# A change to a kernel

A Trainium2 kernel in raw Bass. Each change is traced through the code before it is run; then its result is given, and at the end why.

## The inputs

From the reference program:

~~~python
kernel_name = 'mk_rec_standalone_d1_rec_r8_d56f49'
~~~

The reference program's inputs, by name, type and shape:

~~~text
r_feature_vals: float32 [1024, 39]
r_feature_ids: int32 [1024, 39]
L0_rec_emb: float32 [125000, 16]
L0_rec_bias_emb: float32 [125000, 1]
L0_rec_cin_W0: float32 [200, 1521]
L0_rec_cin_b0: float32 [200]
L0_rec_cin_W1: float32 [200, 3900]
L0_rec_cin_b1: float32 [200]
L0_rec_cin_W2: float32 [200, 3900]
L0_rec_cin_b2: float32 [200]
L0_rec_dnn_W0: float32 [400, 624]
L0_rec_dnn_b0: float32 [400]
L0_rec_dnn_W1: float32 [400, 400]
L0_rec_dnn_b1: float32 [400]
L0_rec_fc_W: float32 [1, 800]
L0_rec_fc_b: float32 [1]
~~~

## The kernel

This version passes the check below.

~~~python
from contextlib import ExitStack
import concourse.bass as bass
from concourse import mybir
P = 128
BATCH = 1024
FIELDS = 39
DIM = 16
VOCAB = 125000
EMB_COLS = DIM + 1
OUTS = 200
HID = 100
DNN = 400
TILES = BATCH // P
CHUNKS = TILES * DIM
SHIFTS = FIELDS // 2 + 1
PAIRS = SHIFTS * FIELDS
X_ROW = FIELDS + SHIFTS - 1
K_LAYER = [PAIRS, HID * FIELDS, HID * FIELDS]
KT = [-(-(k + 1) // P) for k in K_LAYER]
KT_ALL = sum(KT)
COL0 = [P * sum(KT[:n]) for n in range(3)]
QUARTER = 32
H_QUARTER = HID // 4
Q_COLS = QUARTER * KT[1]
GROUP = 4
GROUPS = [-(-k // GROUP) for k in KT]
RING = 4
PIECES = [1, 4, 4]
HSPLIT = [-(-(2 * GROUP * QUARTER * j) // FIELDS) for j in range(4)] + [H_QUARTER]
WHOLE = [None, 6, 3]
assert 4 * Q_COLS == P * KT[1] == P * KT[2] and H_QUARTER * FIELDS < Q_COLS
DENSE_K = [FIELDS * DIM, DNN]
ROWS = [[P] * k for k in KT] + [[min(P, k - t) for t in range(0, k, P)] for k in DENSE_K]
SIZE = [GROUP, GROUP, GROUP, 2, GROUP]
GROUPS += [-(-len(ROWS[job]) // SIZE[job]) for job in (3, 4)]
FIRST, SECOND = 3, 4
DKT = len(ROWS[FIRST]) + len(ROWS[SECOND])
STAGE = 1000
STAGES = 8
F32 = mybir.dt.float32
F32R = mybir.dt.float32r
I32 = mybir.dt.int32
ALU = mybir.AluOpType
ACT = mybir.ActivationFunctionType
AX_X = mybir.AxisListType.X
SPLIT_GROUPS = [GROUPS[0], GROUPS[1] - 1, GROUPS[2] - 1]
STEP = sum(SPLIT_GROUPS)
LAST = CHUNKS - 1
DENSE_STEP = GROUPS[FIRST] + GROUPS[SECOND]
CIN_GROUPS = STEP * CHUNKS
assert STEP % RING == 0 and DENSE_STEP % RING == 0
def first_group(i):
    return 2 * SPLIT_GROUPS[0] + SPLIT_GROUPS[1] + STEP * (i - 1)
def dense_group(i):
    return CIN_GROUPS + GROUPS[FIRST] + DENSE_STEP * (i - 1)
SLOT = first_group(1) % RING
DENSE_SLOT = dense_group(1) % RING
def groups_of(job, c):
    return [(job, c, q) for q in range(GROUPS[job])]
def whole(job, q):
    return job in (1, 2) and q == WHOLE[job]
def splits_in(groups):
    return sum(1 for job, c, q in groups if not whole(job, q))
def step_groups(i):
    l0, l1 = groups_of(0, i + 1), groups_of(1, i)
    return l0[:1] + l1[:3] + l0[1:] + l1[3:] + groups_of(2, i - 1)
L0_DONE = 4
L1_DONE = 9
def dense_groups(i):
    return groups_of(FIRST, i) + groups_of(SECOND, i - 1)
def group_tiles(job, q):
    return range(SIZE[job] * q, min(SIZE[job] * (q + 1), len(ROWS[job])))
def group_parts(job, q):
    parts = []
    for t in group_tiles(job, q):
        at = (t % SIZE[job]) * P
        if parts and parts[-1][0] == ROWS[job][t]:
            parts[-1] = (parts[-1][0], slice(parts[-1][1].start, at + P))
        else:
            parts.append((ROWS[job][t], slice(at, at + P)))
    return parts
def weights_at(layer, t):
    before = sum(KT[n] - (GROUP if WHOLE[n] is not None else 0) for n in range(layer))
    skipped = WHOLE[layer] is not None and t >= GROUP * (WHOLE[layer] + 1)
    return (before + t - (GROUP if skipped else 0)) * 2 * OUTS
def start_groups():
    return groups_of(0, 0) + groups_of(0, 1) + groups_of(1, 0)
def is_first(c):
    return isinstance(c, int) and c == 0
def tail_groups():
    return groups_of(1, LAST) + groups_of(2, LAST - 1) + groups_of(2, LAST) + groups_of(FIRST, 0) + dense_groups(1)
def rec_kernel(nc, x_store, vals, ids, table, w0_ab, w0_ba, w1, w2, d0, d0_b, d1, d1_b, fc_w, fc_b, out):
    with ExitStack() as ctx:
        def sb(name, shape, dt):
            return ctx.enter_context(nc.sbuf_tensor(name, shape, dt))
        def sem(name):
            return ctx.enter_context(nc.semaphore(name))
        W = sb("W", [P, weights_at(2, KT[2])], F32R)
        w_whole = sb("w_whole", [P, 2, GROUP, OUTS], F32)
        x_whole = sb("x_whole", [P, 2, GROUP * P], F32)
        prods = sb("prods", [P, KT_ALL * P], F32)
        xhi = sb("xhi", [P, RING, GROUP * P], F32R)
        xlo = sb("xlo", [P, RING, GROUP * P], F32R)
        xin = sb("xin", [P, 2 * DIM * X_ROW], F32)
        xq = sb("xq", [P, 2, 4, DIM * FIELDS], F32)
        raw = sb("raw", [P, FIELDS * EMB_COLS], F32)
        val = sb("val", [P, TILES * FIELDS], F32)
        idi = sb("idi", [P, TILES * FIELDS], I32)
        idf = sb("idf", [P, TILES * FIELDS], F32)
        neg = sb("neg", [P, TILES * FIELDS], F32)
        idx = sb("idx", [P, FIELDS], I32)
        fbias = sb("fbias", [P, TILES * FIELDS], F32)
        ident = sb("ident", [P, P], F32)
        fcw = sb("fcw", [P, 2 * OUTS + DNN], F32)
        fcb = sb("fcb", [P, 1], F32)
        acc_lo = sb("acc_lo", [P, 3, OUTS], F32)
        acc_sum = sb("acc_sum", [P, 3, OUTS], F32)
        hq = [sb("h1q", [P, 4, H_QUARTER], F32), sb("h2q", [P, 4, H_QUARTER], F32)]
        spent = sb("spent", [P, 3, OUTS], F32)
        part = sb("part", [P, 3 * CHUNKS], F32)
        dense_part = sb("dense_part", [P, TILES], F32)
        sums = sb("sums", [P, 4 * TILES], F32)
        total = sb("total", [P, 3 * TILES], F32)
        score = sb("score", [P, TILES], F32)
        n0, n1 = len(ROWS[FIRST]) * DNN, len(ROWS[SECOND]) * DNN
        raw_d0 = prods[:, 0:n0].rearrange("p (k o) -> p k o", o=DNN)
        raw_d1 = prods[:, n0:n0 + n1].rearrange("p (k o) -> p k o", o=DNN)
        dense_bias = prods[:, n0 + n1:n0 + n1 + 2 * DNN]
        dense_w = W[:, 0:DKT * 2 * DNN].rearrange("p (k two o) -> p k two o", two=2, o=DNN)
        assert n0 + n1 + 2 * DNN <= COL0[2] and DKT * 2 * DNN <= weights_at(2, 0)
        dense_x = raw[:, 0:DENSE_K[0]]
        at = COL0[2]
        dense_sum = [prods[:, at:at + DNN], prods[:, at + DNN:at + 2 * DNN]]
        dense_h = prods[:, at + 2 * DNN:at + 3 * DNN]
        dense_spent = prods[:, at + 3 * DNN:at + 4 * DNN]
        def quartered_products(layer):
            return prods[:, COL0[layer]:COL0[layer] + 4 * Q_COLS].rearrange("p (q c) -> p q c", q=4)
        turn = [ctx.enter_context(nc.psum_tensor(f"turn{r}", [P, GROUP * P], F32)) for r in range(RING)]
        acc = [ctx.enter_context(nc.psum_tensor(f"acc{n}", [P, 512], F32)) for n in range(3)]
        s_small = sem("small_loaded")
        s_wwhole = sem("whole_weights_loaded")
        s_fc = sem("fc_loaded")
        s_stage = [sem(f"staged{n}") for n in range(STAGES)]
        s_wsum = sem("w0_summed")
        s_whi = sem("weights_high")
        s_wlo = sem("weights_low")
        s_pad = sem("pads_set")
        s_ident = sem("ident_set")
        s_ids = sem("ids_step")
        s_mark = sem("pool_waited")
        s_idx = sem("idx_copied")
        s_gather = sem("rows_gathered")
        s_xin = sem("inputs_scaled")
        s_xstore = sem("inputs_stored")
        s_xq = sem("inputs_quartered")
        s_prod = [sem(f"products{n}") for n in range(3)]
        s_turn = [sem(f"turned{n}") for n in range(5)]
        s_xhi = sem("x_high")
        s_xlo = sem("x_low")
        s_mm = sem("split_group_multiplied")
        s_mmw = [None, sem("whole_group1_multiplied"), sem("whole_group2_multiplied")]
        s_acclo = [sem(f"acc_low_copied{n}") for n in range(3)]
        s_acc = [sem(f"acc_summed{n}") for n in range(5)]
        s_hq = [sem("h1_quartered"), sem("h2_quartered")]
        s_dot = [sem(f"fc_dotted{n}") for n in range(3)]
        s_draw = sem("dense_raw_loaded")
        s_dwhi = sem("dense_weights_high")
        s_dwlo = sem("dense_weights_low")
        s_dx = sem("dense_x_copied")
        s_dh = sem("dense_hidden")
        s_ddot = sem("dense_dotted")
        s_fin = sem("final_step")
        s_out = sem("output_stored")
        block = ctx.enter_context(nc.Block())
        per = STAGE // OUTS
        pieces = []
        for layer, src in ((0, w0_ab), (1, w1), (2, w2)):
            for t0, t1 in ([(0, KT[0])] if layer == 0 else
                           [(0, GROUP * WHOLE[layer]), (GROUP * (WHOLE[layer] + 1), KT[layer])]):
                for t in range(t0, t1, per):
                    n = min(per, t1 - t)
                    pieces.append((src, t, weights_at(layer, t), n, "first" if layer == 0 else "whole"))
                    if layer == 0:
                        pieces.append((w0_ba, t, weights_at(layer, t), n, "second"))
        splits = [i for i, p in enumerate(pieces) if p[4] != "first"]
        def staged(i):
            return prods[:, STAGE * (i % STAGES):STAGE * (i % STAGES) + pieces[i][3] * OUTS]
        def splits_before_reuse(i):
            old = i - STAGES + (pieces[i - STAGES][4] == "first")
            return sum(1 for k in splits if k <= old)
        def split_source(i):
            return staged(i - 1 if pieces[i][4] == "second" else i).rearrange("p (k o) -> p k o", o=OUTS)
        def weight_half(i, half):
            _, _, at, n, _ = pieces[i]
            return W[:, at:at + n * 2 * OUTS].rearrange("p (k two o) -> p k two o", two=2, o=OUTS)[:, :, half, :]
        @block.sync
        def _(sp):
            sp.dma_start(idi[:], ids.rearrange("(p t) m -> p (t m)", p=P)).then_inc(s_small, 16)
            sp.dma_start(val[:], vals.rearrange("(p t) m -> p (t m)", p=P)).then_inc(s_small, 16)
            for i, (src, t, at, n, kind) in enumerate(pieces):
                if i >= STAGES:
                    sp.wait_ge(s_wlo, splits_before_reuse(i))
                sp.dma_start(staged(i).rearrange("p (k o) -> p k o", k=n),
                             src[:, t:t + n, :]).then_inc(s_stage[i % STAGES], 16)
            for n, src in ((1, w1), (2, w2)):
                sp.dma_start(w_whole[:, n - 1, :, :],
                             src[:, GROUP * WHOLE[n]:GROUP * (WHOLE[n] + 1), :]).then_inc(s_wwhole, 16)
            sp.dma_start(fcw[:], fc_w.partition_broadcast(P)).then_inc(s_fc, 16)
            sp.dma_start(fcb[:], fc_b.partition_broadcast(P)).then_inc(s_fc, 16)
            def quarter_inputs(tile, reuse):
                sp.wait_ge(s_xin, 3 * tile + 3)
                if reuse:
                    sp.wait_ge(s_prod[2], (tile - 1) * (PIECES[2] * DIM))
                sp.dma_start(x_store[bass.ds(tile * P, P), :].rearrange("p (d m) -> p d m", m=FIELDS),
                             xin[:, bass.ds((tile % 2) * (DIM * X_ROW), DIM * X_ROW)].rearrange(
                                 "p (d x) -> p d x", x=X_ROW)[:, :, 0:FIELDS]).then_inc(s_xstore, 16)
                sp.wait_ge(s_xstore, 16 * tile + 16)
                for i in range(4):
                    sp.dma_start(xq[QUARTER * i:QUARTER * (i + 1), bass.ds(tile % 2, 1), :, :].squeeze(1),
                                 x_store[bass.ds(tile * P, P), :].rearrange(
                                     "(q s) x -> s q x", q=4)).then_inc(s_xq, 16)
            quarter_inputs(0, False)
            quarter_inputs(1, False)
            with sp.Fori(2, TILES) as tile:
                quarter_inputs(tile, True)
            sp.wait_ge(s_turn[0], GROUPS[0] * CHUNKS)
            sp.wait_ge(s_turn[1], GROUPS[1] * CHUNKS)
            sp.dma_start(raw_d0, d0).then_inc(s_draw, 16)
            sp.dma_start(raw_d1, d1).then_inc(s_draw, 16)
            sp.dma_start(dense_bias[:, 0:DNN], d0_b.partition_broadcast(P)).then_inc(s_draw, 16)
            sp.dma_start(dense_bias[:, DNN:2 * DNN], d1_b.partition_broadcast(P)).then_inc(s_draw, 16)
            def load_dense(tile):
                sp.dma_start(dense_x, x_store[bass.ds(tile * P, P), :]).then_inc(s_dx, 16)
            load_dense(0)
            with sp.Fori(1, TILES) as tile:
                sp.wait_ge(s_turn[FIRST], GROUPS[FIRST] * tile)
                load_dense(tile)
            sp.wait_ge(s_fin, 6)
            sp.dma_start(out.rearrange("(p t) -> p t", p=P), score[:]).then_inc(s_out, 16)
            sp.wait_ge(s_out, 16)
        @block.gpsimd
        def _(pool):
            def waited():
                pool.sem_inc(s_mark, 1)
            def copy_idx(tile):
                nc.gpsimd.tensor_copy(idx[:], idi[:, bass.ds(tile * FIELDS, FIELDS)]).then_inc(s_idx, 1)
                pool.wait_ge(s_idx, tile + 1)
                waited()
            def gather(m):
                nc.gpsimd.indirect_dma_start(
                    out=raw[:, m * EMB_COLS:(m + 1) * EMB_COLS], out_offset=None, in_=table,
                    in_offset=bass.IndirectOffsetOnAxis(ap=idx[:, m:m + 1], axis=0)).then_inc(s_gather, 16)
            def scale(tile):
                pool.wait_ge(s_gather, tile * (16 * FIELDS) + 16 * FIELDS)
                waited()
                rows = raw[:].rearrange("p (m d) -> p d m", d=EMB_COLS)
                v = val[:, bass.ds(tile * FIELDS, FIELDS)]
                x = xin[:, bass.ds((tile % 2) * (DIM * X_ROW), DIM * X_ROW)].rearrange("p (d x) -> p d x", x=X_ROW)
                more = X_ROW - FIELDS
                nc.gpsimd.tensor_tensor(x[:, :, 0:FIELDS], rows[:, 0:DIM, :],
                                        v.unsqueeze(1).broadcast_to([P, DIM, FIELDS]), ALU.mult).then_inc(s_xin, 1)
                nc.gpsimd.tensor_tensor(x[:, :, FIELDS:X_ROW], rows[:, 0:DIM, 0:more],
                                        v[:, 0:more].unsqueeze(1).broadcast_to([P, DIM, more]),
                                        ALU.mult).then_inc(s_xin, 1)
                nc.gpsimd.tensor_tensor(fbias[:, bass.ds(tile * FIELDS, FIELDS)], rows[:, DIM, :], v,
                                        ALU.mult).then_inc(s_xin, 1)
                pool.wait_ge(s_xin, 3 * tile + 3)
                waited()
            def product0(c, tile, d, reuse):
                if reuse:
                    pool.wait_ge(s_turn[0], GROUPS[0] * c)
                    waited()
                x = xin[:, bass.ds((tile % 2) * (DIM * X_ROW) + d * X_ROW, X_ROW)]
                wrapped = bass.AP(tensor=x.tensor, offset=x.offset, ap=[list(x.ap[0]), [1, SHIFTS], [1, FIELDS]])
                nc.gpsimd.tensor_tensor(
                    prods[:, 0:PAIRS].rearrange("p (s a) -> p s a", a=FIELDS),
                    x[:, 0:FIELDS].unsqueeze(1).broadcast_to([P, SHIFTS, FIELDS]), wrapped,
                    ALU.mult).then_inc(s_prod[0], 1)
            def product(layer, c, tile, d, reuse):
                pool.wait_ge(s_hq[layer - 1], 4 * c + 4)
                waited()
                out = quartered_products(layer)
                x = xq[:].rearrange("p t q x -> p (t q) x")
                x = x[:, bass.ds((tile % 2) * 4, 4), bass.ds(d * FIELDS, FIELDS)]
                for j in range(PIECES[layer]):
                    a, b = HSPLIT[j], HSPLIT[j + 1]
                    if reuse:
                        last = min(2 * j + 3, GROUPS[layer])
                        pool.wait_ge(s_turn[layer], GROUPS[layer] * (c - 1) + last)
                        waited()
                    nc.gpsimd.tensor_tensor(
                        out[:, :, a * FIELDS:b * FIELDS].rearrange("p q (h m) -> p q h m", m=FIELDS),
                        hq[layer - 1][:, :, a:b].unsqueeze(3).broadcast_to([P, 4, b - a, FIELDS]),
                        x.unsqueeze(2).broadcast_to([P, 4, b - a, FIELDS]), ALU.mult).then_inc(s_prod[layer], 1)
            def step(k, m):
                def chunk(m):
                    return k * DIM + m, k + m // DIM, m % DIM
                product0(*chunk(m + 1), True)
                product(1, *chunk(m), True)
                product(2, *chunk(m - 1), True)
            SCALE_AT = 12
            nc.gpsimd.memset(ident[:], 0.0).then_inc(s_ident, 1)
            pool.wait_ge(s_ident, 1)
            nc.gpsimd.affine_select(out=ident[:], in_=ident[:], compare_op=ALU.not_equal, fill=1.0, base=0,
                                    pattern=[[-1, P]], channel_multiplier=1).then_inc(s_ident, 1)
            pool.wait_ge(s_ids, 4)
            copy_idx(0)
            for m in range(FIELDS):
                gather(m)
            pool.wait_ge(s_small, 32)
            scale(0)
            pool.wait_ge(s_pad, 1)
            product0(0, 0, 0, False)
            product0(1, 0, 1, True)
            pool.wait_ge(s_xq, 64)
            product(1, 0, 0, 0, False)
            product0(2, 0, 2, True)
            product(1, 1, 0, 1, True)
            product(2, 0, 0, 0, False)
            with pool.Fori(0, TILES - 1) as k:
                copy_idx(k + 1)
                for j in range(DIM):
                    for m in range(FIELDS):
                        if m * SCALE_AT // FIELDS == j:
                            gather(m)
                    if j == SCALE_AT:
                        pool.wait_ge(s_xq, 64 * k + 64)
                        scale(k + 1)
                    if j == 14:
                        pool.wait_ge(s_xq, 64 * k + 128)
                    step(k, j + 2)
            with pool.Fori(2, DIM - 1) as d:
                t = TILES - 1
                product0(d + (t * DIM + 1), t, d + 1, True)
                product(1, d + t * DIM, t, d, True)
                product(2, d + (t * DIM - 1), t, d - 1, True)
            product(1, LAST, TILES - 1, DIM - 1, True)
            product(2, LAST - 1, TILES - 1, DIM - 2, True)
            product(2, LAST, TILES - 1, DIM - 1, True)
        @block.tensor
        def _(pe):
            def turn_group(n, slot, job, c, q):
                if not (isinstance(n, int) and n < RING):
                    pe.wait_ge(s_xlo, n - (RING - 1))
                if job == 0:
                    pe.wait_ge(s_prod[0], c + 1)
                elif job == FIRST:
                    pe.wait_ge(s_dx, 16 * c + 16)
                else:
                    pe.wait_ge(s_dh, c + 1)
                src = prods if job == 0 else dense_x if job == FIRST else dense_h
                for t in group_tiles(job, q):
                    rows, at = ROWS[job][t], (t % SIZE[job]) * P
                    mm = pe.transpose(turn[slot][0:rows, at:at + P], src[:, t * P:t * P + rows], ident[:])
                mm.then_inc(s_turn[job], 1)
            def multiply_group(n, slot, job, c, q):
                if whole(job, q):
                    pe.wait_ge(s_turn[job], GROUPS[job] * c + (q + 1))
                else:
                    pe.wait_ge(s_xlo, n + 1)
                bank = acc[job] if job < 3 else acc[job - 3]
                first, last = q == 0, q == GROUPS[job] - 1
                if first and not is_first(c):
                    pe.wait_ge(s_acc[job], c)
                elif first and job >= 3:
                    pe.wait_ge(s_acc[job - 3], CHUNKS)
                    pe.wait_ge(s_dwlo, 2)
                tiles = group_tiles(job, q)
                for t in tiles:
                    start, end = first and t == tiles[0], last and t == tiles[-1]
                    rows, at = ROWS[job][t], (t % SIZE[job]) * P
                    if whole(job, q):
                        mm = pe.matmul(bank[:, 0:OUTS], x_whole[:, job - 1, at:at + P],
                                       w_whole[:, job - 1, t % GROUP, :], start=False, stop=False,
                                       skip_group_check=True)
                        continue
                    hi, lo = xhi[0:rows, slot, at:at + P], xlo[0:rows, slot, at:at + P]
                    if job < 3:
                        w = W[:, weights_at(job, t):weights_at(job, t) + 2 * OUTS]
                        pe.matmul(bank[:, 0:2 * OUTS], hi, w, start=start, stop=end, skip_group_check=True)
                        mm = pe.matmul(bank[:, 0:OUTS], lo, w[:, 0:OUTS], start=False, stop=end,
                                       skip_group_check=True)
                    else:
                        k = t if job == FIRST else len(ROWS[FIRST]) + t
                        whi, wlo = dense_w[0:rows, k, 0, :], dense_w[0:rows, k, 1, :]
                        pe.matmul(bank[:, 0:DNN], hi, whi, start=start, stop=False)
                        pe.matmul(bank[:, 0:DNN], hi, wlo, start=False, stop=False)
                        mm = pe.matmul(bank[:, 0:DNN], lo, whi, start=False, stop=end)
                mm.then_inc(s_mmw[job] if whole(job, q) else s_mm, 1)
            def run(n0, slot0, groups, ahead, fresh=False):
                following = groups + ahead
                def turn_ahead(g):
                    if g < len(following) and following[g][0] not in (1, 2):
                        before = splits_in(following[:g])
                        turn_group(n0 + before, (slot0 + before) % RING, *following[g])
                if fresh:
                    for g in range(2):
                        turn_ahead(g)
                for g in range(len(groups)):
                    turn_ahead(g + 2)
                    before = splits_in(groups[:g])
                    multiply_group(n0 + before, (slot0 + before) % RING, *groups[g])
            pe.wait_ge(s_ident, 2)
            pe.wait_ge(s_pad, 1)
            pe.wait_ge(s_wwhole, 32)
            run(0, 0, start_groups(), step_groups(1)[:2], fresh=True)
            run(first_group(1), SLOT, step_groups(1), step_groups(2)[:2])
            with pe.Fori(2, LAST - 1) as i:
                run(first_group(i), SLOT, step_groups(i), step_groups(i + 1)[:2])
            run(first_group(LAST - 1), SLOT, step_groups(LAST - 1), tail_groups()[:2])
            run(first_group(LAST), SLOT, tail_groups(), dense_groups(2)[:2])
            with pe.Fori(2, TILES - 1) as i:
                run(dense_group(i), DENSE_SLOT, dense_groups(i), dense_groups(i + 1)[:2])
            run(dense_group(TILES - 1), DENSE_SLOT, dense_groups(TILES - 1), [])
            run(dense_group(TILES), DENSE_SLOT, groups_of(SECOND, TILES - 1), [], fresh=True)
        @block.scalar
        def _(act):
            for s, i in enumerate(splits):
                if pieces[i][4] == "second":
                    act.wait_ge(s_wsum, s + 1)
                else:
                    act.wait_ge(s_stage[i % STAGES], 16 * (i // STAGES + 1))
                nc.scalar.activation(weight_half(i, 0), split_source(i), ACT.Copy).then_inc(s_whi, 1)
            def high(n, slot, job, c, q):
                act.wait_ge(s_turn[job], GROUPS[job] * c + (q + 1))
                if not (isinstance(n, int) and n < RING):
                    act.wait_ge(s_mm, n - (RING - 1))
                for rows, cols in group_parts(job, q):
                    op = nc.scalar.activation(xhi[0:rows, slot, cols], turn[slot][0:rows, cols], ACT.Copy)
                op.then_inc(s_xhi, 1)
            def low_copy(layer, c, n_last):
                act.wait_ge(s_mm, n_last + 1)
                if not is_first(c):
                    act.wait_ge(s_acc[layer], c)
                nc.scalar.activation(acc_lo[:, layer, :], acc[layer][:, OUTS:2 * OUTS],
                                     ACT.Copy).then_inc(s_acclo[layer], 1)
            def quarter(layer, c, i):
                act.wait_ge(s_acc[layer], c + 1)
                if not is_first(c):
                    act.wait_ge(s_prod[layer + 1], PIECES[layer + 1] * c)
                for q in range(4):
                    op = nc.scalar.activation(
                        hq[layer][QUARTER * i:QUARTER * (i + 1), q, :],
                        acc_sum[QUARTER * q:QUARTER * (q + 1), layer, H_QUARTER * i:H_QUARTER * (i + 1)], ACT.Relu)
                op.then_inc(s_hq[layer], 1)
            def dense_relu(tile):
                act.wait_ge(s_acc[FIRST], tile + 1)
                if not is_first(tile):
                    act.wait_ge(s_turn[SECOND], tile)
                nc.scalar.activation(dense_h, dense_sum[0], ACT.Relu).then_inc(s_dh, 1)
            def dense_split(n, src, k0):
                act.wait_ge(s_draw, 64)
                act.wait_ge(s_mm, first_group(LAST) + SPLIT_GROUPS[1])
                nc.scalar.activation(dense_w[:, k0:k0 + n, 0, :], src, ACT.Copy).then_inc(s_dwhi, 1)
            def run(n0, slot0, groups, then):
                for g in range(len(groups)):
                    if not whole(groups[g][0], groups[g][2]):
                        before = splits_in(groups[:g])
                        high(n0 + before, (slot0 + before) % RING, *groups[g])
                    for what in then.get(g, ()):
                        what()
            run(0, 0, start_groups(), {
                1: [lambda: low_copy(0, 0, 1)] + [lambda i=i: quarter(0, 0, i) for i in range(4)],
                5: [lambda: low_copy(0, 1, 3)],
                11: [lambda i=i: quarter(0, 1, i) for i in range(4)]})
            def step(i, n, second=False):
                groups = step_groups(i)
                then = {g: [] for g in range(len(groups))}
                if second:
                    then[1] += [lambda: low_copy(1, i - 1, n - 1)]
                    then[2] += [lambda k=k: quarter(1, i - 1, k) for k in range(4)]
                else:
                    then[1] += [lambda: low_copy(2, i - 2, n - 1)]
                then[L0_DONE + 2] += [lambda: low_copy(0, i + 1, n + splits_in(groups[:L0_DONE]))]
                for k in range(4):
                    then[L0_DONE + 3 + k // 2] += [lambda k=k: quarter(0, i + 1, k)]
                    then[L1_DONE + 5 + k // 2] += [lambda k=k: quarter(1, i, k)]
                then[L1_DONE + 2] += [lambda: low_copy(1, i, n + splits_in(groups[:L1_DONE]))]
                run(n, SLOT, groups, then)
            step(1, first_group(1), second=True)
            with act.Fori(2, LAST - 1) as i:
                step(i, first_group(i))
            step(LAST - 1, first_group(LAST - 1))
            n = first_group(LAST)
            tail = tail_groups()
            def last_number(g):
                return n + splits_in(tail[:g])
            run(n, SLOT, tail, {
                1: [lambda: low_copy(2, LAST - 2, n - 1)],
                9: [lambda: low_copy(1, LAST, last_number(7))],
                11: [lambda: quarter(1, LAST, 0), lambda: quarter(1, LAST, 1)],
                12: [lambda: quarter(1, LAST, 2), lambda: quarter(1, LAST, 3)],
                17: [lambda: low_copy(2, LAST - 1, last_number(15))],
                18: [lambda: dense_split(len(ROWS[FIRST]), raw_d0, 0)],
                20: [lambda: dense_split(len(ROWS[SECOND]), raw_d1, len(ROWS[FIRST]))],
                25: [lambda: low_copy(2, LAST, last_number(23))],
                28: [lambda: dense_relu(0)]})
            with act.Fori(2, TILES - 1) as i:
                run(dense_group(i), DENSE_SLOT, dense_groups(i), {0: [lambda: dense_relu(i - 1)]})
            run(dense_group(TILES - 1), DENSE_SLOT, dense_groups(TILES - 1), {0: [lambda: dense_relu(TILES - 2)]})
            dense_relu(TILES - 1)
            run(dense_group(TILES), DENSE_SLOT, groups_of(SECOND, TILES - 1), {})
        @block.vector
        def _(dve):
            dve.wait_ge(s_small, 32)
            nc.vector.tensor_copy(idf[:], idi[:]).then_inc(s_ids, 1)
            dve.wait_ge(s_ids, 1)
            nc.vector.tensor_scalar(neg[:], idf[:], 0.0, float(VOCAB), ALU.is_lt, ALU.mult).then_inc(s_ids, 1)
            dve.wait_ge(s_ids, 2)
            nc.vector.tensor_tensor(idf[:], idf[:], neg[:], ALU.add).then_inc(s_ids, 1)
            dve.wait_ge(s_ids, 3)
            nc.vector.tensor_scalar(idi[:], idf[:], 0.0, float(VOCAB - 1), ALU.max, ALU.min).then_inc(s_ids, 1)
            for s, i in enumerate(splits):
                if pieces[i][4] == "second":
                    for k in (i - 1, i):
                        dve.wait_ge(s_stage[k % STAGES], 16 * (k // STAGES + 1))
                    nc.vector.tensor_tensor(staged(i - 1), staged(i - 1), staged(i), ALU.add).then_inc(s_wsum, 1)
                dve.wait_ge(s_whi, s + 1)
                nc.vector.tensor_tensor(weight_half(i, 1), split_source(i), weight_half(i, 0).bitcast(F32),
                                        ALU.subtract).then_inc(s_wlo, 1)
            dve.wait_ge(s_wlo, len(splits))
            for layer in range(3):
                if layer == 0:
                    nc.vector.memset(prods[:, PAIRS:PAIRS + 1], 1.0)
                    nc.vector.memset(prods[:, PAIRS + 1:KT[0] * P], 0.0)
                else:
                    pad, one = quartered_products(layer), H_QUARTER * FIELDS
                    nc.vector.memset(pad[:, :, one:one + 1], 1.0)
                    last = nc.vector.memset(pad[:, :, one + 1:Q_COLS], 0.0)
            last.then_inc(s_pad, 1)
            dve.wait_ge(s_fc, 32)
            def turn_group(n, slot, layer, c, q):
                dve.wait_ge(s_prod[layer], PIECES[layer] * c + (q // 2 + 1))
                tiles = len(group_tiles(layer, q))
                if whole(layer, q):
                    if not is_first(c):
                        dve.wait_ge(s_mmw[layer], c)
                    place = x_whole[:, layer - 1, 0:tiles * P]
                else:
                    dve.wait_ge(s_xlo, n - (RING - 1))
                    place = turn[slot][:, 0:tiles * P]
                at = group_tiles(layer, q)[0] * QUARTER
                src = quartered_products(layer)[:, :, at:at + tiles * QUARTER]
                nc.vector.transpose(place.rearrange("p (t q s) -> p t q s", q=4, s=QUARTER),
                                    src.rearrange("p q (t k) -> p t q k", k=QUARTER)).then_inc(s_turn[layer], 1)
            def low(n, slot, job, c, q):
                dve.wait_ge(s_xhi, n + 1)
                for rows, cols in group_parts(job, q):
                    op = nc.vector.tensor_tensor(xlo[0:rows, slot, cols], turn[slot][0:rows, cols],
                                                 xhi[0:rows, slot, cols].bitcast(F32), ALU.subtract)
                op.then_inc(s_xlo, 1)
            def add(layer, c):
                dve.wait_ge(s_acclo[layer], c + 1)
                if not is_first(c):
                    dve.wait_ge(s_dot[layer], c)
                    if layer < 2:
                        dve.wait_ge(s_hq[layer], 4 * c)
                nc.vector.tensor_tensor(acc_sum[:, layer, :], acc[layer][:, 0:OUTS], acc_lo[:, layer, :],
                                        ALU.add).then_inc(s_acc[layer], 1)
            def dot(layer, c):
                o, f, n = ((HID, 0, HID), (HID, HID, HID), (0, 2 * HID, OUTS))[layer]
                dve.wait_ge(s_acc[layer], c + 1)
                nc.vector.scalar_tensor_tensor(
                    out=spent[:, layer, 0:n], in0=acc_sum[:, layer, o:o + n], scalar=0.0, in1=fcw[:, f:f + n],
                    op0=ALU.max, op1=ALU.mult,
                    accum_out=part[:, bass.ds(c + layer * CHUNKS, 1)]).then_inc(s_dot[layer], 1)
            def dense_add(layer, tile):
                last = dense_group(tile) + 2 if layer == 0 else dense_group(tile + 1) + 3
                if layer == 0 and is_first(tile):
                    last = CIN_GROUPS + 2
                dve.wait_ge(s_mm, last + 1)
                if not is_first(tile):
                    if layer == 0:
                        dve.wait_ge(s_dh, tile)
                    else:
                        dve.wait_ge(s_ddot, tile)
                nc.vector.tensor_tensor(dense_sum[layer], acc[layer][:, 0:DNN],
                                        dense_bias[:, layer * DNN:(layer + 1) * DNN],
                                        ALU.add).then_inc(s_acc[FIRST + layer], 1)
            def dense_dot(tile):
                dve.wait_ge(s_acc[SECOND], tile + 1)
                nc.vector.scalar_tensor_tensor(
                    out=dense_spent, in0=dense_sum[1], scalar=0.0, in1=fcw[:, 2 * OUTS:2 * OUTS + DNN],
                    op0=ALU.max, op1=ALU.mult,
                    accum_out=dense_part[:, bass.ds(tile, 1)]).then_inc(s_ddot, 1)
            def dense_split(s, n, src, k0):
                dve.wait_ge(s_dwhi, s + 1)
                nc.vector.tensor_tensor(dense_w[:, k0:k0 + n, 1, :], src, dense_w[:, k0:k0 + n, 0, :].bitcast(F32),
                                        ALU.subtract).then_inc(s_dwlo, 1)
            def run(n0, slot0, groups, then, ahead=()):
                following = groups + list(ahead)
                for g in range(len(groups)):
                    if g + 2 < len(following) and following[g + 2][0] in (1, 2):
                        before = splits_in(following[:g + 2])
                        turn_group(n0 + before, (slot0 + before) % RING, *following[g + 2])
                    if not whole(groups[g][0], groups[g][2]):
                        before = splits_in(groups[:g])
                        low(n0 + before, (slot0 + before) % RING, *groups[g])
                    for what in then.get(g, ()):
                        what()
            run(0, 0, start_groups(), {
                1: [lambda: add(0, 0), lambda: dot(0, 0)],
                5: [lambda: add(0, 1), lambda: dot(0, 1)]}, step_groups(1)[:2])
            def step(i, n, second=False, last=False):
                ahead = tail_groups()[:2] if last else step_groups(i + 1)[:2]
                run(n, SLOT, step_groups(i), {
                    1: [(lambda: add(1, i - 1)) if second else (lambda: add(2, i - 2))],
                    2: [(lambda: dot(1, i - 1)) if second else (lambda: dot(2, i - 2))],
                    L0_DONE + 2: [lambda: add(0, i + 1)],
                    L0_DONE + 3: [lambda: dot(0, i + 1)],
                    L1_DONE + 2: [lambda: add(1, i)],
                    L1_DONE + 3: [lambda: dot(1, i)]}, ahead)
            step(1, first_group(1), second=True)
            with dve.Fori(2, LAST - 1) as i:
                step(i, first_group(i))
            step(LAST - 1, first_group(LAST - 1), last=True)
            run(first_group(LAST), SLOT, tail_groups(), {
                1: [lambda: add(2, LAST - 2)],
                2: [lambda: dot(2, LAST - 2)],
                9: [lambda: add(1, LAST)],
                10: [lambda: dot(1, LAST)],
                17: [lambda: add(2, LAST - 1)],
                18: [lambda: dot(2, LAST - 1), lambda: dense_split(0, len(ROWS[FIRST]), raw_d0, 0)],
                20: [lambda: dense_split(1, len(ROWS[SECOND]), raw_d1, len(ROWS[FIRST]))],
                25: [lambda: add(2, LAST)],
                26: [lambda: dot(2, LAST)],
                28: [lambda: dense_add(0, 0)]})
            def dense_step(i):
                run(dense_group(i), DENSE_SLOT, dense_groups(i), {
                    0: [lambda: dense_add(0, i - 1)],
                    1: [lambda: dense_add(1, i - 2), lambda: dense_dot(i - 2)]})
            with dve.Fori(2, TILES - 1) as i:
                dense_step(i)
            dense_step(TILES - 1)
            dense_add(0, TILES - 1)
            dense_add(1, TILES - 2)
            dense_dot(TILES - 2)
            run(dense_group(TILES), DENSE_SLOT, groups_of(SECOND, TILES - 1), {})
            n = dense_group(TILES)
            dve.wait_ge(s_mm, n + 1)
            dve.wait_ge(s_ddot, TILES - 1)
            nc.vector.tensor_tensor(dense_sum[1], acc[1][:, 0:DNN], dense_bias[:, DNN:2 * DNN],
                                    ALU.add).then_inc(s_acc[SECOND], 1)
            dense_dot(TILES - 1)
            for layer in range(3):
                dve.wait_ge(s_dot[layer], CHUNKS)
            dve.wait_ge(s_xin, 3 * TILES)
            nc.vector.tensor_reduce(sums[:, 0:3 * TILES], part[:].rearrange("p (n d) -> p n d", d=DIM),
                                    AX_X, ALU.add).then_inc(s_fin, 1)
            nc.vector.tensor_reduce(sums[:, 3 * TILES:4 * TILES], fbias[:].rearrange("p (t m) -> p t m", m=FIELDS),
                                    AX_X, ALU.add).then_inc(s_fin, 1)
            dve.wait_ge(s_fin, 2)
            T = TILES
            nc.vector.tensor_tensor(total[:, 0:T], sums[:, 0:T], sums[:, T:2 * T], ALU.add).then_inc(s_fin, 1)
            nc.vector.tensor_tensor(total[:, T:2 * T], sums[:, 2 * T:3 * T], sums[:, 3 * T:4 * T],
                                    ALU.add).then_inc(s_fin, 1)
            dve.wait_ge(s_fin, 4)
            nc.vector.tensor_tensor(total[:, 2 * T:3 * T], total[:, 0:T], total[:, T:2 * T], ALU.add).then_inc(s_fin, 1)
            dve.wait_ge(s_fin, 5)
            dve.wait_ge(s_ddot, TILES)
            nc.vector.scalar_tensor_tensor(out=score[:], in0=total[:, 2 * T:3 * T], scalar=fcb[:, 0:1],
                                           in1=dense_part[:], op0=ALU.add, op1=ALU.add).then_inc(s_fin, 1)
def kernel(**inputs):
    import numpy as np
    import concourse.bacc as bacc
    from concourse.bass_utils import run_bass_kernel_spmd
    a = {k: np.asarray(v) for k, v in inputs.items()}
    def rows_to_tiles(rows, tiles):
        full = np.zeros((tiles * P, rows.shape[1]), np.float32)
        full[:rows.shape[0]] = rows
        return np.ascontiguousarray(full.reshape(tiles, P, -1).transpose(1, 0, 2))
    w0 = a["L0_rec_cin_W0"]
    field = np.arange(FIELDS)
    left = np.tile(field, SHIFTS)
    right = (left + np.repeat(np.arange(SHIFTS), FIELDS)) % FIELDS
    ab = np.concatenate([w0[:, left * FIELDS + right].T, a["L0_rec_cin_b0"][None]])
    ba = np.zeros((PAIRS, OUTS), np.float32)
    ba[FIELDS:] = w0[:, right[FIELDS:] * FIELDS + left[FIELDS:]].T
    def quartered_rows(n):
        used = H_QUARTER * FIELDS
        full = np.zeros((4, Q_COLS, OUTS), np.float32)
        full[:, :used] = a[f"L0_rec_cin_W{n}"].T.reshape(4, used, OUTS)
        full[0, used] = a[f"L0_rec_cin_b{n}"]
        return np.ascontiguousarray(
            full.reshape(4, KT[n], QUARTER, OUTS).transpose(0, 2, 1, 3).reshape(P, KT[n], OUTS))
    d0 = a["L0_rec_dnn_W0"].reshape(DNN, FIELDS, DIM).transpose(2, 1, 0).reshape(DIM * FIELDS, DNN)
    arrays = {
        "vals": a["r_feature_vals"],
        "ids": a["r_feature_ids"],
        "table": np.concatenate([a["L0_rec_emb"], a["L0_rec_bias_emb"]], axis=1),
        "w0_ab": rows_to_tiles(ab, KT[0]),
        "w0_ba": rows_to_tiles(ba, KT[0]),
        "w1": quartered_rows(1),
        "w2": quartered_rows(2),
        "d0": rows_to_tiles(d0, len(ROWS[FIRST])),
        "d0_b": a["L0_rec_dnn_b0"],
        "d1": rows_to_tiles(a["L0_rec_dnn_W1"].T, len(ROWS[SECOND])),
        "d1_b": a["L0_rec_dnn_b1"],
        "fc_w": a["L0_rec_fc_W"].reshape(-1),
        "fc_b": a["L0_rec_fc_b"],
    }
    nc = bacc.Bacc("TRN2", target_bir_lowering=False, num_devices=1)
    args = [nc.dram_tensor(n, v.shape, mybir.dt.from_np(v.dtype), kind="ExternalInput").ap()
            for n, v in arrays.items()]
    args.append(nc.dram_tensor("scores", (BATCH,), F32, kind="ExternalOutput").ap())
    x_store = nc.dram_tensor("x_store", (BATCH, DIM * FIELDS), F32, kind="Internal").ap()
    rec_kernel(nc, x_store, *args)
    r = run_bass_kernel_spmd(nc, [{n: np.ascontiguousarray(v) for n, v in arrays.items()}], core_ids=[0])
    return r.results[0]["scores"]
~~~

## The check

Each version is built for the chip and then run in the instruction-level simulator with its race detector on. The run must end, and the outputs must be finite and agree with the reference within bounds. A version can fail by a data race, a semaphore race, a deadlock, NaN or inf, wrong values, a read of memory that it has not written, or a refusal by the build. The simulator fills memory that was never written with NaN and refuses most reads of bytes that still belong to an earlier tile. The race detector takes semaphore waits and drains, with what follows from them, as order. Queue order serves between TensorE's matmuls and transposes, except in the row-tile case below; on another engine it does not order a compute instruction's write after an earlier compute instruction's read, whatever the distance. It also counts as data races, when nothing orders them, two engines on one PSUM bank and 32-partition quadrant, reads included; two matmuls from different row tiles of one tiling mode into one bank and quadrant; and two Pool instructions in which different Q7 cores both read or both write the same 16 partitions, the cores being counted from each operand's start partition. A wait on an engine's compute instruction covers its earlier compute instructions. Most reads of SBUF or PSUM bytes last written under another tensor's name are refused, padding included.

## Change 1, to the kernel above

~~~diff
--- before.py
+++ after.py
@@ -66,6 +66,7 @@
     return l0[:1] + l1[:3] + l0[1:] + l1[3:] + groups_of(2, i - 1)
 L0_DONE = 4
 L1_DONE = 9
+LOW_AT = 1
 def dense_groups(i):
     return groups_of(FIRST, i) + groups_of(SECOND, i - 1)
 def group_tiles(job, q):
@@ -113,8 +114,8 @@
         ident = sb("ident", [P, P], F32)
         fcw = sb("fcw", [P, 2 * OUTS + DNN], F32)
         fcb = sb("fcb", [P, 1], F32)
-        acc_lo = sb("acc_lo", [P, 3, OUTS], F32)
-        acc_sum = sb("acc_sum", [P, 3, OUTS], F32)
+        ident_r = sb("ident_r", [P, P], F32R)
+        acc_lo = sb("acc_lo", [P, 3, OUTS], F32R)
         hq = [sb("h1q", [P, 4, H_QUARTER], F32), sb("h2q", [P, 4, H_QUARTER], F32)]
         spent = sb("spent", [P, 3, OUTS], F32)
         part = sb("part", [P, 3 * CHUNKS], F32)
@@ -146,6 +147,7 @@
         s_wlo = sem("weights_low")
         s_pad = sem("pads_set")
         s_ident = sem("ident_set")
+        s_ident_r = sem("ident_r_set")
         s_ids = sem("ids_step")
         s_mark = sem("pool_waited")
         s_idx = sem("idx_copied")
@@ -160,7 +162,7 @@
         s_mm = sem("split_group_multiplied")
         s_mmw = [None, sem("whole_group1_multiplied"), sem("whole_group2_multiplied")]
         s_acclo = [sem(f"acc_low_copied{n}") for n in range(3)]
-        s_acc = [sem(f"acc_summed{n}") for n in range(5)]
+        s_acc = [sem(f"acc_whole{n}") for n in range(5)]
         s_hq = [sem("h1_quartered"), sem("h2_quartered")]
         s_dot = [sem(f"fc_dotted{n}") for n in range(3)]
         s_draw = sem("dense_raw_loaded")
@@ -361,9 +363,15 @@
                 bank = acc[job] if job < 3 else acc[job - 3]
                 first, last = q == 0, q == GROUPS[job] - 1
                 if first and not is_first(c):
-                    pe.wait_ge(s_acc[job], c)
+                    if job >= 3:
+                        pe.wait_ge(s_acc[job], c)
+                    else:
+                        pe.wait_ge(s_dot[job], c)
+                        if job < 2:
+                            pe.wait_ge(s_hq[job], 4 * c)
                 elif first and job >= 3:
-                    pe.wait_ge(s_acc[job - 3], CHUNKS)
+                    pe.wait_ge(s_dot[job - 3], CHUNKS)
+                    pe.wait_ge(s_hq[job - 3], 4 * CHUNKS)
                     pe.wait_ge(s_dwlo, 2)
                 tiles = group_tiles(job, q)
                 for t in tiles:
@@ -387,7 +395,11 @@
                         pe.matmul(bank[:, 0:DNN], hi, wlo, start=False, stop=False)
                         mm = pe.matmul(bank[:, 0:DNN], lo, whi, start=False, stop=end)
                 mm.then_inc(s_mmw[job] if whole(job, q) else s_mm, 1)
-            def run(n0, slot0, groups, ahead, fresh=False):
+            def add_low(layer, c):
+                pe.wait_ge(s_acclo[layer], c + 1)
+                pe.matmul(acc[layer][:, 0:OUTS], ident_r[:], acc_lo[:, layer, :], start=False, stop=True,
+                          skip_group_check=True).then_inc(s_acc[layer], 1)
+            def run(n0, slot0, groups, ahead, then, fresh=False):
                 following = groups + ahead
                 def turn_ahead(g):
                     if g < len(following) and following[g][0] not in (1, 2):
@@ -400,21 +412,32 @@
                     turn_ahead(g + 2)
                     before = splits_in(groups[:g])
                     multiply_group(n0 + before, (slot0 + before) % RING, *groups[g])
+                    if g in then:
+                        add_low(*then[g])
             pe.wait_ge(s_ident, 2)
             pe.wait_ge(s_pad, 1)
             pe.wait_ge(s_wwhole, 32)
-            run(0, 0, start_groups(), step_groups(1)[:2], fresh=True)
-            run(first_group(1), SLOT, step_groups(1), step_groups(2)[:2])
+            pe.wait_ge(s_ident_r, 1)
+            run(0, 0, start_groups(), step_groups(1)[:2], {1: (0, 0), 5: (0, 1), 11: (1, 0)}, fresh=True)
+            def step(i, second=False, last=False):
+                then = {L0_DONE + LOW_AT + 1: (0, i + 1), L1_DONE + LOW_AT + 1: (1, i)}
+                if not second:
+                    then[LOW_AT] = (2, i - 2)
+                run(first_group(i), SLOT, step_groups(i), (tail_groups() if last else step_groups(i + 1))[:2], then)
+            step(1, second=True)
             with pe.Fori(2, LAST - 1) as i:
-                run(first_group(i), SLOT, step_groups(i), step_groups(i + 1)[:2])
-            run(first_group(LAST - 1), SLOT, step_groups(LAST - 1), tail_groups()[:2])
-            run(first_group(LAST), SLOT, tail_groups(), dense_groups(2)[:2])
+                step(i)
+            step(LAST - 1, last=True)
+            run(first_group(LAST), SLOT, tail_groups(), dense_groups(2)[:2],
+                {LOW_AT: (2, LAST - 2), 8 + LOW_AT: (1, LAST), 15: (2, LAST - 1), 24 + LOW_AT: (2, LAST)})
             with pe.Fori(2, TILES - 1) as i:
-                run(dense_group(i), DENSE_SLOT, dense_groups(i), dense_groups(i + 1)[:2])
-            run(dense_group(TILES - 1), DENSE_SLOT, dense_groups(TILES - 1), [])
-            run(dense_group(TILES), DENSE_SLOT, groups_of(SECOND, TILES - 1), [], fresh=True)
+                run(dense_group(i), DENSE_SLOT, dense_groups(i), dense_groups(i + 1)[:2], {})
+            run(dense_group(TILES - 1), DENSE_SLOT, dense_groups(TILES - 1), [], {})
+            run(dense_group(TILES), DENSE_SLOT, groups_of(SECOND, TILES - 1), [], {}, fresh=True)
         @block.scalar
         def _(act):
+            act.wait_ge(s_ident, 2)
+            nc.scalar.activation(ident_r[:], ident[:], ACT.Copy).then_inc(s_ident_r, 1)
             for s, i in enumerate(splits):
                 if pieces[i][4] == "second":
                     act.wait_ge(s_wsum, s + 1)
@@ -441,7 +464,7 @@
                 for q in range(4):
                     op = nc.scalar.activation(
                         hq[layer][QUARTER * i:QUARTER * (i + 1), q, :],
-                        acc_sum[QUARTER * q:QUARTER * (q + 1), layer, H_QUARTER * i:H_QUARTER * (i + 1)], ACT.Relu)
+                        acc[layer][QUARTER * q:QUARTER * (q + 1), H_QUARTER * i:H_QUARTER * (i + 1)], ACT.Relu)
                 op.then_inc(s_hq[layer], 1)
             def dense_relu(tile):
                 act.wait_ge(s_acc[FIRST], tile + 1)
@@ -462,19 +485,17 @@
             run(0, 0, start_groups(), {
                 1: [lambda: low_copy(0, 0, 1)] + [lambda i=i: quarter(0, 0, i) for i in range(4)],
                 5: [lambda: low_copy(0, 1, 3)],
-                11: [lambda i=i: quarter(0, 1, i) for i in range(4)]})
+                11: [lambda i=i: quarter(0, 1, i) for i in range(4)]
+                    + [lambda: low_copy(1, 0, first_group(1) - 1)] + [lambda i=i: quarter(1, 0, i) for i in range(4)]})
             def step(i, n, second=False):
                 groups = step_groups(i)
                 then = {g: [] for g in range(len(groups))}
-                if second:
-                    then[1] += [lambda: low_copy(1, i - 1, n - 1)]
-                    then[2] += [lambda k=k: quarter(1, i - 1, k) for k in range(4)]
-                else:
+                if not second:
                     then[1] += [lambda: low_copy(2, i - 2, n - 1)]
                 then[L0_DONE + 2] += [lambda: low_copy(0, i + 1, n + splits_in(groups[:L0_DONE]))]
                 for k in range(4):
                     then[L0_DONE + 3 + k // 2] += [lambda k=k: quarter(0, i + 1, k)]
-                    then[L1_DONE + 5 + k // 2] += [lambda k=k: quarter(1, i, k)]
+                    then[L1_DONE + 4 + k // 2] += [lambda k=k: quarter(1, i, k)]
                 then[L1_DONE + 2] += [lambda: low_copy(1, i, n + splits_in(groups[:L1_DONE]))]
                 run(n, SLOT, groups, then)
             step(1, first_group(1), second=True)
@@ -490,7 +511,7 @@
                 9: [lambda: low_copy(1, LAST, last_number(7))],
                 11: [lambda: quarter(1, LAST, 0), lambda: quarter(1, LAST, 1)],
                 12: [lambda: quarter(1, LAST, 2), lambda: quarter(1, LAST, 3)],
-                17: [lambda: low_copy(2, LAST - 1, last_number(15))],
+                15: [lambda: low_copy(2, LAST - 1, last_number(15))],
                 18: [lambda: dense_split(len(ROWS[FIRST]), raw_d0, 0)],
                 20: [lambda: dense_split(len(ROWS[SECOND]), raw_d1, len(ROWS[FIRST]))],
                 25: [lambda: low_copy(2, LAST, last_number(23))],
@@ -549,19 +570,13 @@
                     op = nc.vector.tensor_tensor(xlo[0:rows, slot, cols], turn[slot][0:rows, cols],
                                                  xhi[0:rows, slot, cols].bitcast(F32), ALU.subtract)
                 op.then_inc(s_xlo, 1)
-            def add(layer, c):
-                dve.wait_ge(s_acclo[layer], c + 1)
-                if not is_first(c):
-                    dve.wait_ge(s_dot[layer], c)
-                    if layer < 2:
-                        dve.wait_ge(s_hq[layer], 4 * c)
-                nc.vector.tensor_tensor(acc_sum[:, layer, :], acc[layer][:, 0:OUTS], acc_lo[:, layer, :],
-                                        ALU.add).then_inc(s_acc[layer], 1)
             def dot(layer, c):
                 o, f, n = ((HID, 0, HID), (HID, HID, HID), (0, 2 * HID, OUTS))[layer]
                 dve.wait_ge(s_acc[layer], c + 1)
+                if layer < 2:
+                    dve.wait_ge(s_hq[layer], 4 * c + 4)
                 nc.vector.scalar_tensor_tensor(
-                    out=spent[:, layer, 0:n], in0=acc_sum[:, layer, o:o + n], scalar=0.0, in1=fcw[:, f:f + n],
+                    out=spent[:, layer, 0:n], in0=acc[layer][:, o:o + n], scalar=0.0, in1=fcw[:, f:f + n],
                     op0=ALU.max, op1=ALU.mult,
                     accum_out=part[:, bass.ds(c + layer * CHUNKS, 1)]).then_inc(s_dot[layer], 1)
             def dense_add(layer, tile):
@@ -599,30 +614,24 @@
                     for what in then.get(g, ()):
                         what()
             run(0, 0, start_groups(), {
-                1: [lambda: add(0, 0), lambda: dot(0, 0)],
-                5: [lambda: add(0, 1), lambda: dot(0, 1)]}, step_groups(1)[:2])
+                1: [lambda: dot(0, 0)],
+                11: [lambda: dot(0, 1)]}, step_groups(1)[:2])
             def step(i, n, second=False, last=False):
                 ahead = tail_groups()[:2] if last else step_groups(i + 1)[:2]
                 run(n, SLOT, step_groups(i), {
-                    1: [(lambda: add(1, i - 1)) if second else (lambda: add(2, i - 2))],
-                    2: [(lambda: dot(1, i - 1)) if second else (lambda: dot(2, i - 2))],
-                    L0_DONE + 2: [lambda: add(0, i + 1)],
-                    L0_DONE + 3: [lambda: dot(0, i + 1)],
-                    L1_DONE + 2: [lambda: add(1, i)],
-                    L1_DONE + 3: [lambda: dot(1, i)]}, ahead)
+                    0 if second else 3: [(lambda: dot(1, i - 1)) if second else (lambda: dot(2, i - 2))],
+                    L0_DONE + 5: [lambda: dot(0, i + 1)],
+                    L1_DONE + 6: [lambda: dot(1, i)]}, ahead)
             step(1, first_group(1), second=True)
             with dve.Fori(2, LAST - 1) as i:
                 step(i, first_group(i))
             step(LAST - 1, first_group(LAST - 1), last=True)
             run(first_group(LAST), SLOT, tail_groups(), {
-                1: [lambda: add(2, LAST - 2)],
                 2: [lambda: dot(2, LAST - 2)],
-                9: [lambda: add(1, LAST)],
-                10: [lambda: dot(1, LAST)],
-                17: [lambda: add(2, LAST - 1)],
-                18: [lambda: dot(2, LAST - 1), lambda: dense_split(0, len(ROWS[FIRST]), raw_d0, 0)],
+                13: [lambda: dot(1, LAST)],
+                15: [lambda: dot(2, LAST - 1)],
+                18: [lambda: dense_split(0, len(ROWS[FIRST]), raw_d0, 0)],
                 20: [lambda: dense_split(1, len(ROWS[SECOND]), raw_d1, len(ROWS[FIRST]))],
-                25: [lambda: add(2, LAST)],
                 26: [lambda: dot(2, LAST)],
                 28: [lambda: dense_add(0, 0)]})
             def dense_step(i):
~~~

### Trace

1. The diff in order.
 - `LOW_AT = 1` is new.
 - `acc_sum` goes, `ident_r` [128,128] F32R arrives, and `acc_lo` becomes F32R.
 - `s_ident_r` is new. `s_acc` is renamed; its entries 0..2 get a new incrementer.
 - `multiply_group` swaps its `s_acc` waits for `s_dot` and `s_hq` (banks acc0..2).
 - `add_low` is a new identity matmul into `acc[layer][:, 0:OUTS]`, placed by a `then` map in PE's `run`.
 - ScalarE writes `ident_r`. `quarter` reads PSUM. Some `low_copy` and `quarter` calls move.
 - VectorE loses `add`; `dot` reads PSUM and waits `s_hq`; the dots move.

2. Constants. KT = [7,31,31], GROUPS = [2,8,8,3,1], STEP = 2+7+7 = 16, `first_group(1)` = 11. In a step, index 0 is l0 q0, 1-3 are l1 q0-2, 4 is l0 q1, 5-9 are l1 q3-7, and 10-17 are l2 q0-7. Whole groups sit at 8 and 13.

3. Operands of the new matmul. The stationary operand is `ident_r[:]` and the moving one is `acc_lo[:, layer, :]`, 200 columns; both are F32R in SBUF, and ScalarE `Copy` writes both. The output is 200 fp32 columns of one bank. I.T @ lo = lo, so columns 0:200 gain hi·wlo, the value that `add` used to supply. The chunk's `start=True` matmul wrote columns 0:400 and set their bits; the Trainium skill's PSUM page says a matmul without `first_mm` accumulates where the bit is set. Rounding touches only the small low term, so precision holds.

4. First writers. ScalarE does `act.wait_ge(s_ident, 2)` and then fills `ident_r`; PE does `pe.wait_ge(s_ident_r, 1)`. Pool reaches `s_ident` 2 without waiting on anyone else. SBUF shrinks: 2400 bytes leave, 512 arrive.

5. `dot` operands: in0 in PSUM, in1 `fcw` in SBUF, so one PSUM tensor input, which is legal. `quarter` reads PSUM partitions 32q and writes SBUF partitions 32i, 32 partitions each, on ScalarE, also legal. No GpSimd instruction touches PSUM.

6. Could two engines meet on an acc bank? For layer 0, chunk c: PE multiplies; `low_copy` waits `s_mm` past the last split group; `add_low` waits `s_acclo` c+1; `quarter` waits `s_acc` c+1; `dot` waits `s_acc` c+1 and `s_hq` 4c+4; PE's next first matmul waits `s_dot[job]` c and `s_hq[job]` 4c in its own numbering. That is a chain of single owners. Layer 2 has no quarters: low_copy, add_low, dot, next matmul. The whole groups, q6 and q3, precede q7 in PE order, so `s_mm` for q7 covers them.

7. Removed waits. `add` carried `s_dot[layer] >= c`, which kept two dots' writes of `spent` apart. Now dot(c) waits `s_acc` c+1, incremented by a PE instruction queued after PE's wait on `s_dot >= c`; the order follows. `acc_lo` is rewritten only after `act.wait_ge(s_acc[layer], c)`, which the previous `add_low` increments after its read. `hq` reuse is still held by `s_prod[layer + 1]`.

8. Start trip. Indices 0,1 are (0,0), 2,3 are (0,1), and 4-11 are (1,0). PE at 1: turns 3, multiplies 1 (`s_mm` 2), then `add_low(0,0)`. The turn of 3 needs `s_prod[0]` 2, which Pool gives after `s_turn[0]` 2. ScalarE after high(1): low_copy, then the quarters once `s_acc` is 1. VectorE after low(1): dot(0,0). PE at 2 waits `s_dot[0]` 1 and `s_hq[0]` 4, both supplied. PE at 5: `add_low(0,1)`, with ScalarE's copy after high(5). PE had to get low(5), which needs only high(5).

9. Does index 11 of the start deadlock? VectorE first runs turn_group for following[13], (1,1) q0, waiting `s_prod[1]` 5. Pool's product(1,1) needs `s_hq[0]` 8, which is quarter(0,1) on ScalarE at 11. In ScalarE's list that comes before `low_copy(1, 0, first_group(1) - 1)`; it needs `s_acc[0]` 2 (PE at 5) and `s_prod[1]` 4 (product(1,0)). high(11) needs the turn made at VectorE index 9. So `s_hq` reaches 8, Pool proceeds, VectorE turns and lowers number 10, and PE multiplies it (`s_mm` 11). The copy of (1,0) passes, PE adds, and the quarters of (1,0) give `s_hq[1]` 4. VectorE's dot(0,1) at 11 finds `s_hq[0]` 8. The order of those lists is what avoids a cycle.

10. Step 1. VectorE at 0: dot(1,0) needs `s_acc[1]` 1 and `s_hq[1]` 4, already coming. PE at 1 waits `s_dot[1]` 1. `not second` leaves out the layer-2 add on both engines. (2,0) at 10 has integer c = 0 and no wait.

11. Middle trip i. PE add (2,i-2) at 1, ScalarE copy at 1, VectorE dot at 3; PE needs `s_dot[2]` i-1 only at 10. Layer 0: copy and add at 6, quarters at 7 and 8, dot at 9, needed at index 0 of the next step. Layer 1: copy and add at 11, quarters at 13 and 14, dot at 15, needed at next index 1. Each high needs its own group's turn and the multiply four split groups back, and each copy comes after the high of the index at which PE adds. At 13 the quarters wait `s_prod[2]` 4i, which is product(2,i-1); Pool's waits for it are `s_hq[1]` 4i and turns of chunk i-2, both from step i-1. At i = 2, the waits on `s_acc[2]` and acclo are 0 and 1, correct.

12. Tail. (1,127) is 0-7, (2,126) 8-15, (2,127) 16-23, FIRST 24-26. PE adds at 1, 9, 15, 25; the copies are at 1, 9, 15, 25. `last_number(7)` = n+6, `last_number(15)` = n+13, `last_number(23)` = n+20, each the q7 number. The dots are at 2, 13, 15, 26. PE at 8 needs `s_dot[2]` 126, from 2. PE at 16 needs 127, from VectorE at 15, which comes after low(15); moving the copy from 17 to 15 is what allows it. Quarters of (1,127) at 11 and 12 precede the dot at 13.

13. Dense entry. FIRST waits `s_dot[0]` 128 and `s_hq[0]` 512, SECOND `s_dot[1]` 128 and `s_hq[1]` 512; all are produced before 24 and 30. Bank 2 is not used by dense work. `s_acc[3]` and `s_acc[4]` keep VectorE as sole incrementer, and `s_acc[0..2]` now have PE alone, so no wait can be met by mixed increments.

14. Python: each `run` on PE passes `then`; the conditional dictionary key `0 if second else 3` parses and collides with no other key. Nothing still names `acc_sum` or `add`.

15. Weighing. No fault was found. The riskiest new access is VectorE's `dot` reading `acc[layer]` beside ScalarE's `quarter` and PE's next chunk. It is closed by `dve.wait_ge(s_hq[layer], 4 * c + 4)` on one side and `pe.wait_ge(s_dot[job], c)` on the other. The start's index 11 is the tightest point for a deadlock, and it resolves. The forecast is a pass, with residual doubt about a builder rule on the F32R identity matmul.

Verdict before the run: it passes the check (chance of passing: 90 in 100).

### Result

The version passed the check.

## Why change 1 passed

A near version failed with a data race:

~~~text
PsumBankConflict: PSUM bank conflict (core 0): Activation READ(acc0) and the earlier DVE READ(acc0) both use PSUM bank 4, partitions 0-31, and nothing orders them: the earlier instruction is DVE instruction #29 and engine Activation is only synchronized with DVE instructions through #28.
[cut]
~~~

From that version to this one (the hunks that bear on the fault; 4 others are left out):

~~~diff
--- before.py
+++ after.py
@@ -575,4 +574,6 @@
                 o, f, n = ((HID, 0, HID), (HID, HID, HID), (0, 2 * HID, OUTS))[layer]
                 dve.wait_ge(s_acc[layer], c + 1)
+                if layer < 2:
+                    dve.wait_ge(s_hq[layer], 4 * c + 4)
                 nc.vector.scalar_tensor_tensor(
                     out=spent[:, layer, 0:n], in0=acc[layer][:, o:o + n], scalar=0.0, in1=fcw[:, f:f + n],
@@ -615,11 +616,11 @@
             run(0, 0, start_groups(), {
                 1: [lambda: dot(0, 0)],
-                5: [lambda: dot(0, 1)]}, step_groups(1)[:2])
+                11: [lambda: dot(0, 1)]}, step_groups(1)[:2])
             def step(i, n, second=False, last=False):
                 ahead = tail_groups()[:2] if last else step_groups(i + 1)[:2]
                 run(n, SLOT, step_groups(i), {
-                    2: [(lambda: dot(1, i - 1)) if second else (lambda: dot(2, i - 2))],
-                    L0_DONE + 3: [lambda: dot(0, i + 1)],
-                    L1_DONE + 3: [lambda: dot(1, i)]}, ahead)
+                    0 if second else 3: [(lambda: dot(1, i - 1)) if second else (lambda: dot(2, i - 2))],
+                    L0_DONE + 5: [lambda: dot(0, i + 1)],
+                    L1_DONE + 6: [lambda: dot(1, i)]}, ahead)
             step(1, first_group(1), second=True)
             with dve.Fori(2, LAST - 1) as i:
~~~

The risky place is `acc[layer]`. Once `acc_sum` is gone, ScalarE's `quarter` and VectorE's `dot` both read the PSUM bank directly. Both wait for `s_acc[layer]` at c+1, which `add_low` raises, and that wait alone leaves the two readers unordered.

The line that orders them is `dve.wait_ge(s_hq[layer], 4 * c + 4)` in `dot`, because each of the chunk's four `quarter` calls adds 1 to `s_hq[layer]`. The near version's `dot` lacked it. Its message names an Activation read of `acc0` and an earlier DVE read of `acc0` on bank 4, partitions 0-31, with Activation synchronized only through DVE #28. That fits `quarter` against a layer-0 `dot`; which chunk is not shown.

The rule comes from the check and from the PSUM skill page: two engines on one bank and quadrant collide, reads included.

The new wait also needs each layer-0 or layer-1 dot placed where its quarters can run without VectorE's later work. Hence `dot(0, 1)` stands at 11: at 5 it would wait for quarters that ScalarE reaches only at 11, behind turns that VectorE has yet to make. The repair also moved the step's dots to `L0_DONE + 5` and `L1_DONE + 6`. PE closes the cycle with `pe.wait_ge(s_dot[job], c)` before the bank's next chunk. In the kernel before the change, both readers used SBUF `acc_sum`, and only `add` and `low_copy` touched the finished bank, ordered by `s_acclo`.

On a chip. No chip run of this version is shown, and a pass in the simulator leaves that open.

The trace in hindsight. The forecast was right. Step 6 decided it: copy, `add_low`, quarters, dot and next matmul form a chain with one owner of the bank at a time. Step 15 named the same `s_hq` wait that the near version lacks. Steps 8 to 12 checked that the wait causes no deadlock; their recounted values hold, among them `s_prod[1]` 5, `s_hq[0]` 8, n+6, n+13 and n+20. One sentence of step 12 is false: moving the copy from 17 to 15 is not what allows the dot at 15. With the copy left at 17, high(16) and high(17) need only turns that VectorE makes at 14 and at the head of 15, before that dot, and `s_mm` n+12, which PE has passed by 15, so the copy would still be reached. The other steps hold. The pass settles the doubt about the builder accepting the F32R identity matmul.

To carry over. When a change replaces an SBUF copy of a matmul result by direct PSUM reads from two engines, check that a semaphore orders those two reads against each other, and that the instruction made to wait stands late enough in its queue for that wait to be met.
